# A change to a kernel

A Trainium2 kernel in raw Bass. Each change is traced through the code before it is run; then its result is given, and at the end why.

## The inputs

From the reference program:

~~~python
kernel_name = 'mk_seq_preln_d1_jaxref_r4_17151c'
_drawn_inputs = setup_inputs
def setup_inputs(seed: int=0):
    np.random.seed(seed)
    _w = jnp.asarray
    def _L0_attn_setup():
        import jax, jax.numpy as jnp
        import numpy as np
        DIM_MODEL = 512
        DQK = 64
        DV = 64
        NUM_HEADS = 32
        NUM_GROUPS = 8
        H_PER_G = NUM_HEADS // NUM_GROUPS
        ROPE_THETA = 10000.0
        RMS_EPS = 1e-06
        def _rope(x):
            d = x.shape[-1]
            s = x.shape[-2]
            inv_freq = 1.0 / ROPE_THETA ** (jnp.arange(0, d, 2, dtype=jnp.float32) / d)
            ang = jnp.arange(s, dtype=jnp.float32)[:, None] * inv_freq[None, :]
            cos, sin = (jnp.cos(ang), jnp.sin(ang))
            x1, x2 = (x[..., :d // 2], x[..., d // 2:])
            return jnp.concatenate([x1 * cos - x2 * sin, x2 * cos + x1 * sin], axis=-1)
        key = jax.random.key(seed)
        k1, k2, k3 = jax.random.split(key, 3)
        b, s = (2, 512)
        concat = NUM_HEADS * DQK + NUM_GROUPS * (DQK + DV)
        x = jax.random.normal(k1, (b, s, DIM_MODEL), dtype=jnp.float32)
        w_in = jax.random.normal(k2, (concat, DIM_MODEL), dtype=jnp.float32) * DIM_MODEL ** (-0.5)
        w_out = jax.random.normal(k3, (DIM_MODEL, NUM_HEADS * DV), dtype=jnp.float32) * (NUM_HEADS * DV) ** (-0.5)
        rms_w = jnp.ones((DIM_MODEL,), dtype=jnp.float32)
        return {'x': x, 'w_in': w_in, 'w_out': w_out, 'rms_w': rms_w}
    _L0_attn_in = _L0_attn_setup()
    def _L0_ffn_setup():
        import jax, jax.numpy as jnp
        import numpy as np
        D_MODEL = 512
        D_EXPERT = 2048
        EPS = 1e-08
        def ternary_quant(w):
            scale = jnp.mean(jnp.abs(w)) + EPS
            q = jnp.clip(jnp.round(w / scale), -1.0, 1.0) * scale
            return w + jax.lax.stop_gradient(q - w)
        key = jax.random.key(seed)
        k_x, k_up, k_gate, k_down = jax.random.split(key, 4)
        std_in = 1.0 / np.sqrt(D_MODEL)
        std_exp = 1.0 / np.sqrt(D_EXPERT)
        return {'x': jax.random.normal(k_x, (4, 512, D_MODEL), dtype=jnp.float32), 'W_up': jax.random.normal(k_up, (D_EXPERT, D_MODEL), dtype=jnp.float32) * std_in, 'W_gate': jax.random.normal(k_gate, (D_EXPERT, D_MODEL), dtype=jnp.float32) * std_in, 'W_down': jax.random.normal(k_down, (D_MODEL, D_EXPERT), dtype=jnp.float32) * std_exp}
    _L0_ffn_in = _L0_ffn_setup()
    _d = {'L0_attn_x': _L0_attn_in['x'], 'L0_attn_w_in': _L0_attn_in['w_in'], 'L0_attn_w_out': _L0_attn_in['w_out'], 'L0_attn_rms_w': _L0_attn_in['rms_w'], 'L0_ffn_W_up': _L0_ffn_in['W_up'], 'L0_ffn_W_gate': _L0_ffn_in['W_gate'], 'L0_ffn_W_down': _L0_ffn_in['W_down']}
    _x0 = _d['L0_attn_x']
    _d['L0_attn_x'] = jax.random.normal(jax.random.fold_in(jax.random.key(seed), 1), (1, 2048, 512), dtype=_x0.dtype)
    del _x0
    return _d
def setup_inputs(seed=0):
    import zlib
    import numpy as np
    out = dict(_drawn_inputs(seed))
    spreads = {'L0_attn_rms_w': (1.0, 0.6)}
    factors = {}
    for name, (base, spread) in spreads.items():
        noise = np.random.default_rng([zlib.crc32(name.encode()), seed]).standard_normal(out[name].shape)
        drawn = base * np.exp(spread * noise) if base else spread * noise
        out[name] = jnp.asarray(drawn.astype(out[name].dtype))
    for name, factor in factors.items():
        out[name] = (out[name] * factor).astype(out[name].dtype)
    return out
~~~

## The kernel

This version passes the check below. Parts that the changes do not touch are left out, as marked.

~~~python
import math
from contextlib import ExitStack
import numpy as np
import concourse.bass as bass
from concourse import mybir
F32 = mybir.dt.float32
F16 = mybir.dt.float16
BF16 = mybir.dt.bfloat16
ALU = mybir.AluOpType
ACT = mybir.ActivationFunctionType
AX = mybir.AxisListType
P = 128
S = 2048
D = 512
KT = D // P
TT = S // P
DH = 64
GROUPS = 8
HG = 4
ROPED = (HG + 1) * DH
GC = ROPED + DH
C = HG * GROUPS * DH
CT = C // P
CHUNK = 512
TPC = CHUNK // P
NCH = S // CHUNK
E = 2048
ET = E // P
NW = D * E // P
NQ = 4
QC = C // NQ
QN = NW // NQ
LN_EPS = 1e-5
RMS_EPS = 1e-6
Q_EPS = 1e-8
W_SCALE = 256.0
QK_SCALE = 0.25
SCALE = DH ** -0.5 / QK_SCALE ** 2
VU = DH + 1
VL = VU + 1
VW = VL + DH
LEAST = 3e37
def normalise(nc, x, rms_w, resid_dram, yh, yl, ident, ahead):
    x_v = x[0].rearrange("(n p) d -> p n d", p=P)
    r_v = resid_dram.rearrange("(n p) d -> p n d", p=P)
    with ExitStack() as ctx:
        sb = lambda name, shape, dt: ctx.enter_context(nc.sbuf_tensor(name, shape, dt))
        sem = lambda name: ctx.enter_context(nc.semaphore(name))
# ... lines 49 to 61 left out
        pt = ctx.enter_context(nc.psum_tensor("n_pt", [P, TPC, KT, P], F32))
# ... lines 63 to 85 left out
        def _(sp):
# ... lines 87 to 100 left out
            sp.wait_ge(z_out, 16 * NCH)
            sp.wait_ge(ahead_in, 16 * (len(ahead) - 1))
        @block.vector
        def _(dve):
# ... lines 105 to 118 left out
            def layer_norm(b):
                dve.wait_ge(rstd_ready, b + 1)
                if b >= 2:
                    dve.wait_ge(z_ready, TPC * (b - 1))
                    dve.wait_ge(ssq_ready, TPC * (b - 1))
                for t in range(TPC):
                    nc.vector.tensor_scalar(ln[:, b % 2, t, :], xin[:, b * TPC + t, :], mv[:, b % 2, t, 0:1],
                                            rstd[:, b % 2, t:t + 1], ALU.subtract, ALU.mult).then_inc(ln_ready, 1)
            statistics(0)
            layer_norm(0)
            dve.wait_ge(rmsw_in, 16)
            for b in range(NCH):
# ... lines 131 to 141 left out
                for t in range(TPC):
                    cols = slice((b * TPC + t) * P, (b * TPC + t + 1) * P)
                    dve.wait_ge(hi_ready, b * TPC + t + 1)
                    nc.vector.tensor_tensor(yl[:, :, cols], pt[:, t], yh[:, :, cols], ALU.subtract).then_inc(lo_ready, 1)
        @block.gpsimd
        def _(pool):
            def inverse_std(b):
                pool.wait_ge(var_ready, b + 1)
                nc.gpsimd.tensor_tensor(rstd[:, b % 2, :], veps[:, b % 2, :], mhalf[:, :], ALU.pow).then_inc(rstd_ready, 1)
# ... lines 151 to 165 left out
        def _(act):
            def squares(b):
                for t in range(TPC):
                    n = b * TPC + t
                    act.wait_ge(ln_ready, n + 1)
                    if n >= 2:
                        act.wait_ge(ssq_ready, n - 1)
                    nc.scalar.activation(sq[:, n % 2, :], ln[:, b % 2, t, :], ACT.Square,
                                         accum_out=ssq[:, b % 2, t:t + 1]).then_inc(ssq_ready, 1)
            squares(0)
            for b in range(NCH):
# ... lines 177 to 180 left out
                if b < NCH - 1:
                    squares(b + 1)
        @block.tensor
        def _(pe):
            pe.wait_ge(ident_in, 16)
            for n in range(TT):
                pe.wait_ge(y_ready, n + 1)
                if n >= TPC:
                    pe.wait_ge(lo_ready, n - TPC + 1)
                for k in range(KT):
                    last = nc.tensor.transpose(pt[:, n % TPC, k, :], y[:, n % TPC, k * P:(k + 1) * P], ident[:, :])
                last.then_inc(yt_ready, 1)
UNITS = NCH * HG
KEY_TILES = [TPC * (u // HG + 1) for u in range(UNITS)]
FIRST_STEP = [sum(KEY_TILES[:u]) for u in range(UNITS + 1)]
STEPS = FIRST_STEP[UNITS]
PIECES = STEPS
PV_LAG = 5
RING = 10
SBANKS = 3
SIDE = 3
OBANKS = 2
HIGH_LAG = PV_LAG + 2
LOW_OUT_LAG = PV_LAG + 3
OUT_OF_BANK_LAG = 1
SUM_LAG = 2
HI_LAG = 5
QK_LOW_LAG = 6
TILES_KEPT = 4
HEAD = 3
def step_of(i):
    u = max(w for w in range(UNITS) if FIRST_STEP[w] <= i)
    return u, i - FIRST_STEP[u]
def first_query_tile(c, j):
    return max(0, j - TPC * c)
def score_bank(i):
    return i % SBANKS if i < STEPS - 1 else 1
def bank_before(i):
    return next(p for p in range(i - 1, i - 1 - 2 * SBANKS, -1) if score_bank(p % STEPS) == score_bank(i))
EXP_AHEAD = -min(bank_before(i) for i in range(SBANKS + 1))
PIECE_SLOTS = {(0, 1): (0, 32), (0, 2): (32, 72), (0, 3): (72, 132), (1, 0): (132, STEPS)}
def opening():
    idle = [(None, None, [])] * QK_LOW_LAG
    out = [(None, ("proj", 0, t), []) for t in range(TPC)] + idle
    out += [(None, ("proj", 0, TPC + i), [(0, 0, i)]) for i in range(KEY_TILES[0])]
    out += [(None, None, [(0, u, i)]) for u in range(1, HG) for i in range(KEY_TILES[u])]
    return out
def slots():
    jobs = {}
    def place(slots, ahead, c):
        for t in range(TPC):
            jobs[slots[t * len(slots) // TPC]] = ("proj", ahead, TPC * c + t)
    place(range(4, 20), 0, 2)
    place(range(34, 58), 0, 3)
    place(range(78, 116), 1, 0)
    place(range(134, 148), 1, 1)
    pieces = {n: [] for n in range(STEPS)}
    for (ahead, c), (begin, end) in PIECE_SLOTS.items():
        chunk = [(ahead, u, i) for u in range(HG * c, HG * (c + 1)) for i in range(KEY_TILES[u])]
        for n, piece in enumerate(chunk):
            pieces[begin + n * (end - begin) // len(chunk)].append(piece)
    out = [(n, jobs.get(n), pieces[n]) for n in range(STEPS)]
    return out
OPENING = opening()
SLOTS = slots()
FINAL = [(step, job if job and not job[1] else None, [piece for piece in pieces if not piece[0]])
         for step, job, pieces in SLOTS]
LAST = []
def side_work(part):
    return [item for _, job, pieces in part
            for item in [("piece", *p) for p in pieces[:1]] + ([job] if job else []) + [("piece", *p) for p in pieces[1:]]]
OPENING_SIDE = side_work(OPENING)
SLOTS_SIDE = side_work(SLOTS)
FINAL_SIDE = side_work(FINAL)
def side_of(part):
    return OPENING_SIDE if part is OPENING else SLOTS_SIDE if part is SLOTS else FINAL_SIDE
def every_group(group):
    for g in range(GROUPS):
        group(g, g % 2, SLOTS if g < GROUPS - 1 else FINAL)
W_SPLIT = {FIRST_STEP[9] + 3 * kt: kt for kt in range(KT)}
def transfers():
    last_proj = {}
    for n, (_, job, _) in enumerate(SLOTS):
        if job:
            last_proj[job[1], job[2] // TPC] = n
    timed = []
    for c in range(NCH):
        done = (FIRST_STEP[HG * (c + 1)] + LOW_OUT_LAG + 6) % STEPS
        behind = -int(c == NCH - 1)
        timed += [(done, ("turn", c, 0, behind)), (done + 4, ("store", c, 0, behind))]
    for (ahead, c), n in last_proj.items():
        for h in range(HG):
            before = UNITS * ahead + HG * (c - 2) + h
            free = FIRST_STEP[before + 1] + 1
            wanted = next(STEPS * (ahead - a) + m for m, (_, _, pieces) in enumerate(SLOTS)
                          for a, u, i in pieces if u == HG * c + h and i == 0)
            timed.append((max(n + QK_LOW_LAG + 2, free, wanted - 6), ("hh", c, h, ahead)))
        timed.append((n + QK_LOW_LAG + 4, ("k", c, 0, ahead)))
    for n, (_, _, pieces) in enumerate(SLOTS):
        for ahead, u, i in pieces:
            if i == KEY_TILES[u] - 1:
                timed.append((n + 2.5, ("lm", *divmod(u, HG), ahead)))
    wrapped = [(n - STEPS, (*item[:3], item[3] - 1)) if n >= STEPS else (n, item) for n, item in timed]
    return [item for _, item in sorted(wrapped, key=lambda e: e[0])]
TRANSFERS = transfers()
def slot(part, n):
    return part[n] if 0 <= n < len(part) else (None, None, [])
def attention(nc, w_in_t, w_out_t, attn_dram, yh, yl, ident, consts, cos, sin, wraw, raw):
    w_v = w_in_t.rearrange("g (k p) n -> p g k n", p=P)
    out_v = attn_dram.rearrange("x (c t) p (g a) q -> x g c p t (a q)", t=TPC, g=GROUPS)
    with ExitStack() as ctx:
        sb = lambda name, shape, dt: ctx.enter_context(nc.sbuf_tensor(name, shape, dt))
        sem = lambda name: ctx.enter_context(nc.semaphore(name))
# ... lines 294 to 300 left out
        k_hl = sb("k_hl", [P, 2, S], F16)
        k_h1 = sb("k_h1", [P, 2, S], F16)
        v = sb("v", [P, 2, TT, VW], F16)
        q_hh = sb("q_hh", [P, 2, HG, CHUNK], F16)
        q_lm = sb("q_lm", [P, 2, HG, CHUNK], F16)
        mpart = sb("mpart", [P, 2, TPC, NCH], F32)
        p32 = sb("p32", [P, RING, CHUNK], F32)
        pl = sb("pl", [P, RING, CHUNK], F16)
        rden = sb("rden", [P, 2, TPC], F32)
        onorm = sb("onorm", [P, 2, TPC, DH], F32)
        o_hl = sb("o_hl", [P, 2, 2, TPC, HG, DH], F16)
        o_turn = sb("o_turn", [P, 2, 2, TPC, 2 * P], F16)
        credit = sb("credit", [P, 16], F32)
        causal = sb("causal", [P, CHUNK], BF16)
        masked = sb("masked", [P, 2, CHUNK], BF16)
        ps = ctx.enter_context(nc.psum_tensor("a_ps", [P, 8, 512], F32))
        p_high = p32[:, :, :].bitcast(BF16).rearrange("p n (c two) -> p n c two", two=2)[:, :, :, 1]
        sbank = lambda i: ps[:, score_bank(i), :]
        side_bank = lambda part, item: ps[:, SBANKS + side_of(part).index(item) % SIDE, :]
        obank = lambda u: ps[:, SBANKS + SIDE + u % OBANKS, 0:TPC * VU]
        w_out_in = sem("w_out_in")
        ones_set = sem("ones_set")
# ... lines 323 to 330 left out
        v_low = sem("v_low")
        roped_ready = sem("roped_ready")
        qk_high = sem("qk_high")
        qk_low = sem("qk_low")
        hh_in = [[sem(f"hh_in{b}{h}") for h in range(HG)] for b in range(2)]
        lm_in = [[sem(f"lm_in{b}{h}") for h in range(HG)] for b in range(2)]
        k_in = [sem(f"k_in{c}") for c in range(NCH)]
        scores_ready = sem("scores_ready")
        maxs_ready = sem("maxs_ready")
        maxs_used = sem("maxs_used")
        m_ready = sem("m_ready")
        exp_done = sem("exp_done")
        low_ready = sem("low_ready")
        pv_done = sem("pv_done")
        o_out = sem("o_out")
        o_rden = sem("o_rden")
        o_high = sem("o_high")
        o_norm = sem("o_norm")
        o_turned = [sem(f"o_turned{i}") for i in range(2)]
        o_stored = [sem(f"o_stored{i}") for i in range(2)]
        block = ctx.enter_context(nc.Block())
        def unit_part(x, u):
            c, h = divmod(u % UNITS, HG)
            return o_hl[:, c % 2, x, :, h, :]
        def wait_turned(eng, g, u):
            c, h = divmod(u % UNITS, HG)
            if h == 0 and (before := g * NCH // 2 + c // 2):
                eng.wait_ge(o_turned[c % 2], 32 * before)
        def wait_normed(eng, unit):
            if unit >= 0:
                eng.wait_ge(o_norm, unit + 1)
        @block.sync
        def _(sp):
# ... lines 364 to 368 left out
            def query_high(g, c, h, ahead):
                gg = g + ahead
                sp.wait_ge(qk_high, gg * TT + TPC * (c + 1))
                if (before := UNITS * ahead + HG * (c - 2) + h) >= 0:
                    sp.wait_ge(exp_done, g * STEPS + FIRST_STEP[before + 1] + EXP_AHEAD)
                sp.dma_start_transpose(q_hh[:, c % 2, h, :].rearrange("p (t q) -> p t q", t=TPC),
                                       qk_hi[:, c % 2, h].rearrange("p t a d -> p (t a d)")).then_inc(hh_in[c % 2][h], 16)
            def query_low(g, c, h, ahead):
                gg = g + ahead
                sp.wait_ge(qk_low, gg * TT + TPC * (c + 1) + TILES_KEPT)
                sp.wait_ge(m_ready, gg * UNITS + HG * c + h + 1)
                if (before := UNITS * ahead + HG * (c - 2) + h) >= 0:
                    sp.wait_ge(exp_done, g * STEPS + FIRST_STEP[before + 1] + EXP_AHEAD)
                sp.dma_start_transpose(q_lm[:, c % 2, h, :].rearrange("p (t q) -> p t q", t=TPC),
                                       qk_lo[:, c % 2, h].rearrange("p t a d -> p (t a d)")).then_inc(lm_in[c % 2][h], 16)
            def keys(g, c, _, ahead):
                gg, side = g + ahead, (g + ahead) % 2
                sp.wait_ge(qk_high, gg * TT + TPC * (c + 1))
                sp.wait_ge(qk_low, gg * TT + TPC * (c + 1) + TILES_KEPT)
                for to, source in ((k_h1, qk_hi), (k_hl, qk_lo)):
                    sp.dma_start_transpose(to[:, side, c * CHUNK:(c + 1) * CHUNK].rearrange("p (t q) -> p t q", t=TPC),
                                           source[:, c % 2, HG].rearrange("p t a d -> p (t a d)")).then_inc(k_in[c], 16)
            def turn_out(g, c, _, behind):
                gg = g + behind
                if gg < 0:
                    return
                use = gg * NCH // 2 + c // 2
                wait_normed(sp, gg * UNITS + HG * (c + 1) - 1)
                if use:
                    sp.wait_ge(o_stored[c % 2], 32 * use)
                for x in range(2):
                    sp.dma_start_transpose(o_turn[:, c % 2, x].rearrange("p t (a q) -> p (t a) q", q=P),
                                           o_hl[:, c % 2, x].rearrange("p t h d -> p (t h d)")).then_inc(o_turned[c % 2], 16)
            def store(g, c, _, behind):
                gg = g + behind
                if gg < 0:
                    return
                use = gg * NCH // 2 + c // 2
                sp.wait_ge(o_turned[c % 2], 32 * use + 32)
                for x in range(2):
                    sp.dma_start(out_v[x, gg, c], o_turn[:, c % 2, x]).then_inc(o_stored[c % 2], 16)
# ... lines 410 to 423 left out
            for g in range(GROUPS):
                final = g == GROUPS - 1
                if not final:
                    sp.wait_ge(w_low, (g + 1) * KT)
                    load_w(g + 1)
                sp.wait_ge(exp_done, g * STEPS + EXP_AHEAD)
                for kind, c, *arg in TRANSFERS:
                    if final and arg[1] == 1:
# ... lines 432 to 443 left out
            for c in range(NCH):
                sp.wait_ge(k_in[c], 32 * GROUPS)
        @block.tensor
        def _(pe):
            pe.wait_ge(ones_set, 2)
            def group(g, par, part):
                def side_read(kind, ahead, *arg):
                    if kind == "piece":
                        pe.wait_ge(maxs_used, (g + ahead) * PIECES + FIRST_STEP[arg[0]] + arg[1] + 1)
                    else:
                        pe.wait_ge(v_low, (g + ahead) * TT + arg[0] + 1)
                def take_bank(*item):
                    r = side_of(part).index(item)
                    if r >= SIDE:
                        side_read(*side_of(part)[r - SIDE])
                    elif part is not OPENING:
                        side_read("piece", 0, HG - 1, KEY_TILES[HG - 1] - 1)
                    return side_bank(part, item)
                def project(ahead, t):
                    if t == 0:
                        pe.wait_ge(w_low, (g + ahead + 1) * KT)
                    bank = take_bank("proj", ahead, t)
                    tok = slice(t * P, (t + 1) * P)
                    passes = [(yh, wh), (yh, wl), (yl, wh)]
                    for kt in range(KT):
                        for n, (a, b) in enumerate(passes):
                            last = nc.tensor.matmul(bank[:, 0:GC], a[:, kt, tok], b[:, kt, :],
                                                    start=(kt == 0 and n == 0), stop=(kt == KT - 1 and n == 2))
                    last.then_inc(misc_ready, 1)
                def max_piece(ahead, u, i):
                    c, h = divmod(u, HG)
                    t, kk = divmod(i, c + 1)
                    if i == 0:
                        pe.wait_ge(hh_in[c % 2][h], 16 * (2 * (g + ahead) + c // 2 + 1))
                        if h == 0:
                            pe.wait_ge(k_in[c], 32 * (g + ahead + 1))
                    bank = take_bank("piece", ahead, u, i)
                    width = CHUNK if kk < c else (t + 1) * P
                    nc.tensor.matmul(bank[:, 0:width], q_hh[:, c % 2, h, t * P:(t + 1) * P],
                                     k_hl[:, par ^ ahead, kk * CHUNK:kk * CHUNK + width], start=True, stop=True)\
                        .then_inc(maxs_ready, 1)
                def scores(i, ahead=0):
                    gg, side = g + ahead, par ^ ahead
                    u, j = step_of(i)
                    c, h = divmod(u, HG)
                    if j == 0:
                        pe.wait_ge(lm_in[c % 2][h], 16 * (2 * gg + c // 2 + 1))
                    pe.wait_ge(exp_done, gg * STEPS + bank_before(i) + 1 + EXP_AHEAD)
                    r = first_query_tile(c, j)
                    diag = j >= TPC * c
                    keys = slice(j * P, (j + 1) * P)
                    out = sbank(i)[:, r * P:CHUNK]
                    nc.tensor.matmul(out, k_hl[:, side, keys], q_hh[:, c % 2, h, r * P:CHUNK], start=True, stop=False)
                    last = nc.tensor.matmul(out, k_h1[:, side, keys], q_lm[:, c % 2, h, r * P:CHUNK],
                                            start=False, stop=not diag)
                    if diag:
                        last = nc.tensor.matmul(sbank(i)[:, r * P:(r + 1) * P], big, mask_kq, start=False, stop=True)
                    last.then_inc(scores_ready, 1)
                def values(i):
                    u, j = step_of(i)
                    c = u // HG
                    if j == 0 and g * UNITS + u >= OBANKS:
                        pe.wait_ge(o_out, g * UNITS + u + 1 - OBANKS)
                    pe.wait_ge(exp_done, g * STEPS + i + 1 + EXP_AHEAD)
                    pe.wait_ge(low_ready, g * STEPS + i + 1)
                    for t in range(first_query_tile(c, j), TPC):
                        o = obank(u)[:, t * VU:(t + 1) * VU]
                        weights = p_high[:, i % RING, t * P:(t + 1) * P]
                        nc.tensor.matmul(o, weights, v[:, par, j, 0:VU], start=(j == 0 and t == 0), stop=False,
                                         skip_group_check=True)
                        nc.tensor.matmul(o[:, 0:DH], weights, v[:, par, j, VL:VW], start=False, stop=False,
                                         skip_group_check=True)
                        last = nc.tensor.matmul(o, pl[:, i % RING, t * P:(t + 1) * P], v[:, par, j, 0:VU],
                                                start=False, stop=(j == TPC * c + t), skip_group_check=True)
                    last.then_inc(pv_done, 1)
                for step, job, pieces in part:
                    if step is not None and step >= HEAD:
                        scores(step)
                    for piece in pieces[:1]:
                        max_piece(*piece)
                    used = step - PV_LAG if step is not None else -1
                    starts_unit = used in FIRST_STEP
                    if used >= 0 and not starts_unit:
                        values(used)
                    if job:
                        project(*job[1:])
                    for piece in pieces[1:]:
                        max_piece(*piece)
                    if starts_unit:
                        values(used)
                if part is not OPENING:
                    for i in range(STEPS - PV_LAG, STEPS):
                        if i >= STEPS - HEAD and part is SLOTS:
                            scores(i - (STEPS - HEAD), ahead=1)
                        values(i)
                else:
                    for i in range(HEAD):
                        scores(i)
            group(0, 0, OPENING)
            every_group(group)
        @block.scalar
        def _(act):
            act.wait_ge(ones_set, 2)
            def group(g, par, part):
                def weights_high(ahead, kt):
                    if kt == 0:
                        act.wait_ge(w_loaded, (g + ahead + 1) * 16)
                    nc.scalar.activation(wh[:, kt, :], wraw[:, kt, :], ACT.Copy, scale=W_SCALE).then_inc(w_high, 1)
                def exps(i, ahead=0):
                    gg = g + ahead
                    u, j = step_of(i)
                    r = first_query_tile(u // HG, j)
                    act.wait_ge(scores_ready, gg * STEPS + i + 1)
                    if i >= RING or ahead:
                        act.wait_ge(pv_done, gg * STEPS + i - RING + 1)
                    nc.scalar.activation(p32[:, i % RING, r * P:CHUNK], sbank(i)[:, r * P:CHUNK], ACT.Exp,
                                         scale=SCALE).then_inc(exp_done, 1)
                def qk_high_part(ahead, t):
                    (c, tt), gg = divmod(t, TPC), g + ahead
                    act.wait_ge(roped_ready, gg * TT + t + 1)
                    if tt == 0 and (ahead or c >= 2):
                        for h in range(HG):
                            act.wait_ge(hh_in[c % 2][h], 16 * (2 * gg + c // 2))
                        act.wait_ge(k_in[(c - 2) % NCH], 32 * (gg + (c >= 2)))
                    turned = rope_a[:, t % TILES_KEPT]
                    nc.scalar.activation(qk_hi[:, c % 2, 0:HG, tt], turned[:, 0:HG].unsqueeze(2).broadcast_to([P, HG, 2, DH]),
                                         ACT.Copy)
                    nc.scalar.activation(qk_hi[:, c % 2, HG, tt, 0, :], turned[:, HG], ACT.Copy)
                    nc.scalar.activation(qk_lo[:, c % 2, HG, tt, 1, :], turned[:, HG], ACT.Copy).then_inc(qk_high, 1)
                def unit_high(u):
                    if g * UNITS + u < 0:
                        return
                    act.wait_ge(o_out, g * UNITS + u + 1)
                    wait_turned(act, g, u)
                    nc.scalar.activation(unit_part(0, u), onorm[:, u % 2], ACT.Copy).then_inc(o_high, 1)
                if part is OPENING:
                    for kt in range(KT):
                        weights_high(0, kt)
                for n in range(len(part) + 1):
                    step = slot(part, n)[0]
                    if job := slot(part, n - HI_LAG)[1]:
                        qk_high_part(*job[1:])
                    if step is not None:
                        if step >= HEAD:
                            exps(step)
                        if step in W_SPLIT and part is SLOTS:
                            weights_high(1, W_SPLIT[step])
                    if step is not None and step - HIGH_LAG in FIRST_STEP:
                        unit_high(FIRST_STEP.index(step - HIGH_LAG) - 1)
                for i in range(HEAD if part in (OPENING, SLOTS) else 0):
                    exps(i, ahead=int(part is SLOTS))
                if part is LAST:
# ... lines 596 to 600 left out
        def _(dve):
            nc.vector.memset(v[:, :, :, DH:DH + 1], 1.0).then_inc(ones_set, 1)
            nc.vector.memset(causal[:, 0:CHUNK - P], 0.0)
            nc.vector.tensor_scalar(causal[:, CHUNK - P:CHUNK], mask_qk, LEAST / 3e4, None, ALU.mult).then_inc(causal_set, 1)
            dve.wait_ge(causal_set, 1)
            for n, (s, ahead) in enumerate(((qk_low, TILES_KEPT), (exp_done, EXP_AHEAD),
                                             (w_loaded, 16))):
                nc.vector.memset(credit[:, n:n + 1], 0.0).then_inc(s, ahead)
            nc.vector.memset(credit[:, 15:16], 0.0).then_inc(ones_set, 1)
            def group(g, par, part):
                def weights_low(ahead, kt):
                    dve.wait_ge(w_high, (g + ahead) * KT + kt + 1)
                    nc.vector.scalar_tensor_tensor(wl[:, kt, :], wraw[:, kt, :], W_SCALE, wh[:, kt, :], ALU.mult,
                                                   ALU.subtract).then_inc(w_low, 1)
                def reduce_piece(ahead, u, i):
                    gg, (c, h), n = g + ahead, divmod(u, HG), FIRST_STEP[u] + i
                    t, kk = divmod(i, c + 1)
                    width = CHUNK if kk < c else (t + 1) * P
                    dve.wait_ge(maxs_ready, gg * PIECES + n + 1)
                    bank = side_bank(part, ("piece", ahead, u, i))[:, 0:width]
                    if kk < c:
                        nc.vector.reduce_max(mpart[:, u % 2, t, kk:kk + 1], bank, AX.X).then_inc(maxs_used, 1)
                    else:
                        if ahead or n >= 2:
                            dve.wait_ge(maxs_used, gg * PIECES + n - 1)
                        nc.vector.tensor_tensor_reduce(masked[:, n % 2, 0:width], bank, causal[:, CHUNK - width:CHUNK], 1.0, -LEAST,
                                                       ALU.add, ALU.max, mpart[:, u % 2, t, kk:kk + 1]).then_inc(maxs_used, 1)
                    if i < KEY_TILES[u] - 1:
                        return
                    dve.wait_ge(maxs_used, gg * PIECES + n + 1)
                    if ahead or c >= 2:
                        dve.wait_ge(lm_in[c % 2][h], 16 * (2 * gg + c // 2))
                    nc.vector.reduce_max(qk_lo[:, c % 2, h, :, 1, 0:1].rearrange("p t a -> p (t a)"),
                                         mpart[:, u % 2, :, 0:c + 1], AX.X).then_inc(m_ready, 1)
                def out_of_bank(ahead, t):
                    gg, side, b = g + ahead, par ^ ahead, t % TILES_KEPT
                    bank = side_bank(part, ("proj", ahead, t))
                    halves = bank[:, 0:ROPED].rearrange("p (h a d) -> p h a d", h=HG + 1, a=2)
                    by_half = lambda a: a.rearrange("p (a d) -> p a d", a=2).unsqueeze(1).broadcast_to([P, HG + 1, 2, DH // 2])
                    roped = lambda a: a[:, b].rearrange("p h (a d) -> p h a d", a=2)
                    dve.wait_ge(misc_ready, gg * TT + t + 1)
                    dve.wait_ge(qk_low, gg * TT + t + 1)
                    nc.vector.tensor_scalar(v[:, side, t, 0:DH], bank[:, ROPED:GC], 1.0 / W_SCALE, None,
                                            ALU.mult).then_inc(v_high, 1)
                    nc.vector.tensor_tensor(roped(rope_a), halves, by_half(cos[:, t, :]), ALU.mult)
                    nc.vector.tensor_tensor(roped(rope_b), halves[:, :, ::-1, :], by_half(sin[:, t, :]), ALU.mult)\
                        .then_inc(rope_parts, 1)
                    dve.wait_ge(v_high, gg * TT + t + 1)
                    nc.vector.scalar_tensor_tensor(v[:, side, t, VL:VW], bank[:, ROPED:GC], 1.0 / W_SCALE,
                                                   v[:, side, t, 0:DH], ALU.mult, ALU.subtract).then_inc(v_low, 1)
                def unit_out(u):
                    by_tile = obank(u).rearrange("p (t w) -> p t w", w=VU)
                    dve.wait_ge(pv_done, g * STEPS + FIRST_STEP[u + 1])
                    wait_normed(dve, g * UNITS + u - 2)
                    nc.vector.reciprocal(rden[:, u % 2, :].unsqueeze(2), by_tile[:, :, DH:DH + 1]).then_inc(o_rden, 1)
                    dve.wait_ge(o_rden, g * UNITS + u + 1)
                    nc.vector.tensor_tensor(onorm[:, u % 2], by_tile[:, :, 0:DH],
                                            rden[:, u % 2, :].unsqueeze(2).broadcast_to([P, TPC, DH]),
                                            ALU.mult).then_inc(o_out, 1)
                if part is OPENING:
                    for kt in range(KT):
                        weights_low(0, kt)
                for n in range(len(part) + 1):
                    step, _, pieces = slot(part, n - 1)
                    for piece in pieces[:1]:
                        reduce_piece(*piece)
                    if step is not None and step - PV_LAG in FIRST_STEP[1:]:
                        unit_out(FIRST_STEP.index(step - PV_LAG) - 1)
                    for piece in pieces[1:]:
                        reduce_piece(*piece)
                    if step is not None:
                        if step in W_SPLIT and part is SLOTS:
                            weights_low(1, W_SPLIT[step])
                    if job := slot(part, n - OUT_OF_BANK_LAG)[1]:
                        out_of_bank(*job[1:])
                if part in (SLOTS, FINAL):
                    unit_out(UNITS - 1)
            group(0, 0, OPENING)
            every_group(group)
        @block.gpsimd
        def _(pool):
            nc.gpsimd.memset(qk_lo[:, :, 0:HG, :, 1, :], 0.0).then_inc(rows_set, 1)
            nc.gpsimd.memset(qk_hi[:, :, HG, :, 1, 1:DH], 0.0).then_inc(rows_set, 1)
            nc.gpsimd.memset(qk_hi[:, :, HG, :, 1, 0:1], -1.0).then_inc(rows_set, 1)
            pool.wait_ge(ones_set, 2)
            def group(g, par, part):
                def low_part(i, ahead=0):
                    u, j = step_of(i)
                    r = first_query_tile(u // HG, j)
                    cols = slice(r * P, CHUNK)
                    pool.wait_ge(exp_done, (g + ahead) * STEPS + i + 1 + EXP_AHEAD)
                    nc.gpsimd.tensor_tensor(pl[:, i % RING, cols], p32[:, i % RING, cols], p_high[:, i % RING, cols],
                                            ALU.subtract).then_inc(low_ready, 1)
                def rope_sum(ahead, t):
                    b = t % TILES_KEPT
                    pool.wait_ge(rope_parts, (g + ahead) * TT + t + 1)
                    nc.gpsimd.tensor_tensor(rope_a[:, b], rope_a[:, b], rope_b[:, b], ALU.add).then_inc(roped_ready, 1)
                def qk_low_part(ahead, t):
                    (c, tt), gg = divmod(t, TPC), g + ahead
                    pool.wait_ge(qk_high, gg * TT + t + 1)
                    if tt == 0 and (ahead or c >= 2):
                        for h in range(HG):
                            pool.wait_ge(lm_in[c % 2][h], 16 * (2 * gg + c // 2))
                        pool.wait_ge(k_in[(c - 2) % NCH], 32 * (gg + (c >= 2)))
                    nc.gpsimd.tensor_tensor(qk_lo[:, c % 2, :, tt, 0, :], rope_a[:, t % TILES_KEPT], qk_hi[:, c % 2, :, tt, 0, :],
                                            ALU.subtract).then_inc(qk_low, 1)
                def unit_low(u):
                    if g * UNITS + u < 0:
                        return
                    pool.wait_ge(o_high, g * UNITS + u + 1)
                    wait_turned(pool, g, u)
                    nc.gpsimd.tensor_tensor(unit_part(1, u), onorm[:, u % 2], unit_part(0, u), ALU.subtract).then_inc(o_norm, 1)
                for n in range(len(part) + 2):
                    step = slot(part, n - 1)[0]
                    if step is not None:
                        if step >= HEAD:
                            low_part(step)
                        if step - LOW_OUT_LAG in FIRST_STEP:
                            unit_low(FIRST_STEP.index(step - LOW_OUT_LAG) - 1)
                    if job := slot(part, n - SUM_LAG)[1]:
                        rope_sum(*job[1:])
                    if job := slot(part, n - QK_LOW_LAG)[1]:
                        qk_low_part(*job[1:])
                for i in range(HEAD if part in (OPENING, SLOTS) else 0):
                    low_part(i, ahead=int(part is SLOTS))
                if part is LAST:
                    unit_low(-1)
            group(0, 0, OPENING)
            every_group(group)
            group(GROUPS, 0, LAST)
def output_projection(nc, raw, ffn_t, ident, attn_dram, resid_dram, tern, scale, x2, xh, xl):
# ... lines 732 to 734 left out
    with ExitStack() as ctx:
        sb = lambda name, shape, dt: ctx.enter_context(nc.sbuf_tensor(name, shape, dt))
        sem = lambda name: ctx.enter_context(nc.semaphore(name))
# ... lines 738 to 752 left out
        ps = ctx.enter_context(nc.psum_tensor("p_ps", [P, 4, 512], F32))
# ... lines 754 to 784 left out
        COMPARED = [range(0, NQ), range(NQ, 2 * NQ)]
        def chunks(eng, steps):
            with eng.Fori(0, NCH - 2) as c:
                steps(c, True, True, True)
            steps(NCH - 2, True, False, True)
            steps(NCH - 1, False, False, False)
        @block.sync
        def _(sp):
            def load_att(n, b):
                for x in range(2):
                    sp.dma_start(att[:, b, x], a_v[:, x, bass.ds(n, 1)].rearrange("p a k q -> p (a k) q")).then_inc(att_in[b], 16)
            def load_z(c):
                tiles = bass.ds(c * TPC, TPC)
                sp.dma_start(x2[:, tiles, :], r_v[:, tiles, :]).then_inc(z_in, 16)
            def load_raw(m, q):
                sp.wait_ge(raw_used, 2 * NQ * m + 2 * q + 2)
                sp.dma_start(raw_q(q), f_v[:, bass.ds(m, 1), q * QN:(q + 1) * QN].rearrange("p a n -> p (a n)"))\
                    .then_inc(raw_in[q], 16)
# ... lines 803 to 821 left out
        @block.tensor
        def _(pe):
            def project(c, t, q):
                b = t % 2
                if q == 0:
                    pe.wait_ge(att_in[b], c * (32 * TPC // 2) + 32 * (t // 2) + 32)
                for k in range(4 * q, 4 * q + 4):
                    for j, (x, w) in enumerate([(0, wh), (0, wl), (1, wh)]):
                        last = nc.tensor.matmul(ybank(b), att[:, b, x, k, :], w[:, k, :], start=(k == 0 and j == 0),
                                                stop=(k == CT - 1 and j == 2))
                if q == NQ - 1:
                    last.then_inc(y_ready, 1)
            pe.wait_ge(ones_set, 1)
            for q in range(NQ):
                pe.wait_ge(raw_used, 2 * q + 2)
                project(0, 0, q)
            def steps(c, quantise, load_next, full):
                for t in range(TPC):
                    i = c * TPC + t
                    for q in range(NQ):
# ... lines 842 to 845 left out
                        if quantise and t == 2 and q == 2:
                            pe.wait_ge(totalled, c + 1)
                            nc.tensor.matmul(abank[:, 0:1], ones[:, :], total[:, bass.ds(c, 1)], start=True,
                                             stop=True).then_inc(spread, 1)
                    pe.wait_ge(ln_ready, i + 1)
                    pe.wait_ge(ln_low, i + 1)
                    for k in range(KT):
                        last = nc.tensor.transpose(lbank[:, k * P:(k + 1) * P], ln[:, k * P:(k + 1) * P], ident[:, :])
# ... lines 854 to 860 left out
            def steps(c, quantise, load_next, full):
                for t in range(TPC):
                    i = c * TPC + t
                    act.wait_ge(ln_turned, i + 2)
                    nc.scalar.activation(xh[:, :, bass.ds(i * P, P)], by_tile(lbank), ACT.Copy).then_inc(ln_high, 1)
                    if quantise and t < 2:
                        for q in (2 * t, 2 * t + 1):
                            act.wait_ge(raw_in[q], 16 * c + 16)
                            nc.scalar.activation(tern[:, bass.ds(c, 1), q * QN:(q + 1) * QN]
                                                 .rearrange("p a n -> p (a n)"), raw_q(q), ACT.Abs,
                                                 accum_out=sums[:, bass.ds(c, 1), q:q + 1]
                                                 .rearrange("p a n -> p (a n)")).then_inc(summed, 1)
            chunks(act, steps)
        @block.vector
        def _(dve):
# ... lines 876 to 880 left out
            for q in range(NQ):
                dve.wait_ge(w_high, q + 1)
                nc.vector.scalar_tensor_tensor(wl[:, 4 * q:4 * q + 4, :], by_tile(raw_q(q)), W_SCALE,
                                               wh[:, 4 * q:4 * q + 4, :], ALU.mult, ALU.subtract).then_inc(raw_used, 2)
            dve.wait_ge(z_in, 16)
            def layer_norm(i, b):
# ... lines 887 to 896 left out
                dve.wait_ge(aggr, i + 1)
                nc.vector.tensor_scalar(veps[:, :], mv[:, 1:2], LN_EPS, None, ALU.add).then_inc(var_ready, 1)
                dve.wait_ge(ln_turned, i + 1)
                dve.wait_ge(rstd_ready, i + 1)
                nc.vector.tensor_scalar(ln[:, :], tile, mv[:, 0:1], rstd[:, :], ALU.subtract,
                                        ALU.mult).then_inc(ln_ready, 1)
            def x_low(i):
                cols = bass.ds(i * P, P)
                dve.wait_ge(ln_high, i + 1)
                nc.vector.tensor_tensor(xl[:, :, cols], by_tile(lbank), xh[:, :, cols], ALU.subtract).then_inc(ln_low, 1)
            def tern_scale(c):
                m = bass.ds(c, 1)
                dve.wait_ge(spread, c + 1)
                nc.vector.tensor_scalar(scale[:, m], abank[:, 0:1], 1.0 / (D * E), Q_EPS,
                                        ALU.mult, ALU.add).then_inc(scaled, 1)
                dve.wait_ge(scaled, 3 * c + 1)
                for side, sign in enumerate((0.5, -0.5)):
                    nc.vector.tensor_scalar(half[:, m, side:side + 1].rearrange("p a n -> p (a n)"), scale[:, m],
                                            sign, None, ALU.mult).then_inc(scaled, 1)
                dve.wait_ge(scaled, 3 * c + 3)
            def compare(c, r):
                n = 2 * NQ * c + r
                limit = lambda side: half[:, bass.ds(c, 1), side:side + 1].rearrange("p a n -> p (a n)")
                dve.wait_ge(tern_ready, n + 1)
                nc.vector.tensor_scalar(below[:, r % 2, :], raw_h(r), limit(1), None, ALU.is_lt)
                compared = nc.vector.tensor_scalar(tern_h(c, r), raw_h(r), limit(0), None, ALU.is_gt)
                compared.then_inc(raw_used, 1)
# ... lines 924 to 943 left out
            def steps(c, quantise, load_next, full):
                m = bass.ds(c, 1)
                for t in range(TPC):
                    pool.wait_ge(var_ready, c * TPC + t + 1)
                    nc.gpsimd.tensor_tensor(rstd[:, :], veps[:, :], mhalf[:, :], ALU.pow).then_inc(rstd_ready, 1)
                    if quantise and t >= 2:
                        for r in COMPARED[t - 2]:
                            pool.wait_ge(raw_used, 2 * NQ * (c + 1) + r + 1)
                            nc.gpsimd.tensor_tensor(tern_h(c, r), tern_h(c, r), below[:, r % 2, :], ALU.subtract)\
                                .then_inc(tern_ready, 1)
            chunks(pool, steps)
def feed_forward(nc, tern, scale, x2, xh, xl, out):
# ... lines 956 to 959 left out
    with ExitStack() as ctx:
        sb = lambda name, shape, dt: ctx.enter_context(nc.sbuf_tensor(name, shape, dt))
        sem = lambda name: ctx.enter_context(nc.semaphore(name))
# ... lines 963 to 968 left out
        ps = ctx.enter_context(nc.psum_tensor("f_ps", [P, 8, 512], F32))
# ... lines 970 to 984 left out
        def _(sp):
            with sp.Fori(0, TT) as i:
                sp.wait_ge(res_ready, i + 3)
                sp.dma_start(o_v[:, bass.ds(i, 1), :], x2[:, bass.ds(i, 1), :]).then_inc(res_out, 16)
            sp.wait_ge(res_out, 16 * TT)
        @block.tensor
        def _(pe):
            def product(bank, w, c, e):
                for k in range(KT):
                    for x in (xh, xl):
                        last = nc.tensor.matmul(bank, w[:, k, e * P:(e + 1) * P], x[:, k, bass.ds(c * CHUNK, CHUNK)],
                                                start=(k == 0 and x is xh), stop=(k == KT - 1 and x is xl))
                return last
            def up_and_gate(c, e):
                pe.wait_ge(silu_ready, c * ET + e + 1)
                product(ubank(e), up, c, e).then_inc(up_ready, 1)
                pe.wait_ge(hid_ready, c * ET + e + 1)
                product(gbank(e), gate, c, e).then_inc(gate_ready, 1)
            def chunk(c, full):
                for e in range(1, ET):
                    up_and_gate(c, e)
                if full:
                    up_and_gate(c + 1, 0)
                pe.wait_ge(h_low, c * ET + ET + 2)
                for t in range(TPC):
                    pe.wait_ge(res_ready, c * TPC + t + 1)
                    for e in range(ET):
                        for h in (hh, hl):
# ... lines 1013 to 1020 left out
        def _(act):
            with act.Fori(0, NCH) as c:
                for e in range(ET):
                    n = c * ET + e
                    act.wait_ge(up_ready, n + 1)
                    act.wait_ge(hid_ready, n + 1)
                    nc.scalar.activation(silu[:, e % 2, :], ubank(e), ACT.Silu, scale=scale[:, 0:1])\
                        .then_inc(silu_ready, 1)
        @block.vector
        def _(dve):
# ... lines 1031 to 1033 left out
            def hidden(c, e):
                n = c * ET + e
                dve.wait_ge(silu_ready, n + 3)
                dve.wait_ge(gate_ready, n + 1)
                dve.wait_ge(h_low, n + 1)
                nc.vector.tensor_tensor(hid[:, e % 2, :], silu[:, e % 2, :], gbank(e), ALU.mult).then_inc(hid_ready, 1)
            def high(c, e):
                dve.wait_ge(hid_ready, c * ET + e + 3)
                nc.vector.tensor_copy(hh[:, e, :], hid[:, e % 2, :]).then_inc(h_high, 1)
            def result(c, t):
                i = c * TPC + t
                tile = x2[:, bass.ds(i, 1), :].rearrange("p a d -> p (a d)")
                dve.wait_ge(down_ready, i + 1)
                nc.vector.scalar_tensor_tensor(tile, dbank(t), sgd[:, :], tile, ALU.mult, ALU.add)\
                    .then_inc(res_ready, 1)
            def chunk(c, full):
                for e in range(1, ET):
                    hidden(c, e)
                    high(c, e - 1)
                high(c, ET - 1)
                if full:
                    hidden(c + 1, 0)
                for t in range(TPC):
                    result(c, t)
# ... lines 1058 to 1063 left out
        def _(pool):
            with pool.Fori(0, NCH) as c:
                for e in range(ET):
                    pool.wait_ge(h_high, c * ET + e + 1)
                    nc.gpsimd.tensor_tensor(hl[:, e, :], hid[:, e % 2, :], hh[:, e, :], ALU.subtract).then_inc(h_low, 1)
def build(nc, x, w_in_t, w_out_t, rms_w, ffn_t, cos_dram, sin_dram, ident_dram, half_consts, out):
    resid = nc.dram_tensor("resid_scratch", (S, D), F32, kind="Internal").ap()
    attn = nc.dram_tensor("attn_scratch", (2, TT, P, CT, P), F16, kind="Internal").ap()
    with nc.sbuf_tensor("raw", [P, NW], F32) as raw, nc.sbuf_tensor("ident_sb", [P, P], F32) as ident:
        with ExitStack() as ctx:
            sb = lambda name, shape, dt: ctx.enter_context(nc.sbuf_tensor(name, shape, dt))
# ... lines 1075 to 1087 left out
        with ExitStack() as ctx:
            sb = lambda name, shape, dt: ctx.enter_context(nc.sbuf_tensor(name, shape, dt))
# ... lines 1090 to 1096 left out
def shape_constants():
    inv_freq = (np.float32(1.0) / np.float32(10000.0) ** (np.arange(0, DH, 2, dtype=np.float32) / np.float32(DH)))
    ang = np.arange(S, dtype=np.float32)[:, None] * inv_freq.astype(np.float32)[None, :]
    cos, sin = np.cos(ang).astype(np.float32), np.sin(ang).astype(np.float32)
    big = np.float16(30000.0)
    key, query = np.arange(P)[:, None], np.arange(P)[None, :]
    half = np.stack([np.eye(P), np.eye(P) * big, np.where(key > query, -big, 0), np.where(query > key, -big, 0)], axis=1)
    unit = np.float32(QK_SCALE / W_SCALE)
    return (np.concatenate([cos, cos], 1) * unit, np.concatenate([-sin, sin], 1) * unit, np.eye(P, dtype=np.float32),
            half.astype(np.float16))
def kernel(L0_attn_x, L0_attn_w_in, L0_attn_w_out, L0_attn_rms_w, L0_ffn_W_up, L0_ffn_W_gate, L0_ffn_W_down):
# ... lines 1108 to 1122 left out
    args = [nc.dram_tensor(n, a.shape, mybir.dt.from_np(a.dtype), kind="ExternalInput").ap() for n, a in arrays.items()]
    out = nc.dram_tensor("out", (1, S, D), F32, kind="ExternalOutput").ap()
# ... lines 1125 to 1127 left out
~~~

## The check

Each version is built for the chip and then run in the instruction-level simulator with its race detector on. The run must end, and the outputs must be finite and agree with the reference within bounds. A version can fail by a data race, a semaphore race, a deadlock, NaN or inf, wrong values, a read of memory that it has not written, or a refusal by the build. The simulator fills memory that was never written with NaN and refuses most reads of bytes that still belong to an earlier tile.

## Change 1, to the kernel above

~~~diff
--- before.py
+++ after.py
@@ -197,8 +197,9 @@
 PIECES = STEPS
 PV_LAG = 5
 RING = 10
-SBANKS = 3
-SIDE = 3
+SBANKS = 2
+SIDE = 4
+BATCH = 4
 OBANKS = 2
 HIGH_LAG = PV_LAG + 2
 LOW_OUT_LAG = PV_LAG + 3
@@ -222,8 +223,9 @@
 def opening():
     idle = [(None, None, [])] * QK_LOW_LAG
     out = [(None, ("proj", 0, t), []) for t in range(TPC)] + idle
-    out += [(None, ("proj", 0, TPC + i), [(0, 0, i)]) for i in range(KEY_TILES[0])]
-    out += [(None, None, [(0, u, i)]) for u in range(1, HG) for i in range(KEY_TILES[u])]
+    first = [(0, u, i) for u in range(HG) for i in range(KEY_TILES[u])]
+    out += [(None, ("proj", 0, TPC + i), first[BATCH * i:BATCH * i + BATCH]) for i in range(TPC)]
+    out += [(None, None, first[i:i + BATCH]) for i in range(BATCH * TPC, len(first), BATCH)]
     return out
 def slots():
     jobs = {}
@@ -237,8 +239,8 @@
     pieces = {n: [] for n in range(STEPS)}
     for (ahead, c), (begin, end) in PIECE_SLOTS.items():
         chunk = [(ahead, u, i) for u in range(HG * c, HG * (c + 1)) for i in range(KEY_TILES[u])]
-        for n, piece in enumerate(chunk):
-            pieces[begin + n * (end - begin) // len(chunk)].append(piece)
+        for n in range(0, len(chunk), BATCH):
+            pieces[begin + n * (end - begin) // len(chunk)] += chunk[n:n + BATCH]
     out = [(n, jobs.get(n), pieces[n]) for n in range(STEPS)]
     return out
 OPENING = opening()
@@ -247,8 +249,7 @@
          for step, job, pieces in SLOTS]
 LAST = []
 def side_work(part):
-    return [item for _, job, pieces in part
-            for item in [("piece", *p) for p in pieces[:1]] + ([job] if job else []) + [("piece", *p) for p in pieces[1:]]]
+    return [item for _, job, pieces in part for item in [("piece", *p) for p in pieces] + ([job] if job else [])]
 OPENING_SIDE = side_work(OPENING)
 SLOTS_SIDE = side_work(SLOTS)
 FINAL_SIDE = side_work(FINAL)
@@ -470,18 +471,20 @@
                             last = nc.tensor.matmul(bank[:, 0:GC], a[:, kt, tok], b[:, kt, :],
                                                     start=(kt == 0 and n == 0), stop=(kt == KT - 1 and n == 2))
                     last.then_inc(misc_ready, 1)
-                def max_piece(ahead, u, i):
+                def max_batch(batch):
+                    ahead, u, i = batch[0]
                     c, h = divmod(u, HG)
-                    t, kk = divmod(i, c + 1)
                     if i == 0:
                         pe.wait_ge(hh_in[c % 2][h], 16 * (2 * (g + ahead) + c // 2 + 1))
                         if h == 0:
                             pe.wait_ge(k_in[c], 32 * (g + ahead + 1))
-                    bank = take_bank("piece", ahead, u, i)
-                    width = CHUNK if kk < c else (t + 1) * P
-                    nc.tensor.matmul(bank[:, 0:width], q_hh[:, c % 2, h, t * P:(t + 1) * P],
-                                     k_hl[:, par ^ ahead, kk * CHUNK:kk * CHUNK + width], start=True, stop=True)\
-                        .then_inc(maxs_ready, 1)
+                    banks = [take_bank("piece", *piece) for piece in batch]
+                    for (_, _, i), bank, keys, rows in zip(batch, banks, (k_h1, k_hl) * (BATCH // 2), (slice(0, DH), slice(DH, P)) * (BATCH // 2)):
+                        t, kk = divmod(i, c + 1)
+                        width = CHUNK if kk < c else (t + 1) * P
+                        nc.tensor.matmul(bank[:, 0:width], q_hh[rows, c % 2, h, t * P:(t + 1) * P],
+                                         keys[rows, par ^ ahead, kk * CHUNK:kk * CHUNK + width], start=True, stop=True)\
+                            .then_inc(maxs_ready, 1)
                 def scores(i, ahead=0):
                     gg, side = g + ahead, par ^ ahead
                     u, j = step_of(i)
@@ -519,16 +522,14 @@
                 for step, job, pieces in part:
                     if step is not None and step >= HEAD:
                         scores(step)
-                    for piece in pieces[:1]:
-                        max_piece(*piece)
+                    for n in range(0, len(pieces), BATCH):
+                        max_batch(pieces[n:n + BATCH])
                     used = step - PV_LAG if step is not None else -1
                     starts_unit = used in FIRST_STEP
                     if used >= 0 and not starts_unit:
                         values(used)
                     if job:
                         project(*job[1:])
-                    for piece in pieces[1:]:
-                        max_piece(*piece)
                     if starts_unit:
                         values(used)
                 if part is not OPENING:
@@ -662,12 +663,10 @@
                         weights_low(0, kt)
                 for n in range(len(part) + 1):
                     step, _, pieces = slot(part, n - 1)
-                    for piece in pieces[:1]:
+                    for piece in pieces:
                         reduce_piece(*piece)
                     if step is not None and step - PV_LAG in FIRST_STEP[1:]:
                         unit_out(FIRST_STEP.index(step - PV_LAG) - 1)
-                    for piece in pieces[1:]:
-                        reduce_piece(*piece)
                     if step is not None:
                         if step in W_SPLIT and part is SLOTS:
                             weights_low(1, W_SPLIT[step])
~~~

### Trace

1. The diff, hunk by hunk.
- Constants: `SBANKS` goes 3 to 2, `SIDE` 3 to 4, and `BATCH = 4` is new. This touches the score and side banks of `ps` and, through `bank_before`, `EXP_AHEAD`.
- `opening()`: pieces go four to a slot. The number of opening slots changes.
- `slots()`: pieces are placed in batches.
- `side_work`: all pieces of a slot come before its job.
- `max_piece` becomes `max_batch`: it takes all banks first, then issues four half-height matmuls that read `k_h1` rows 0-63 or `k_hl` rows 64-127, with matching `q_hh` rows.
- PE loop and DVE loop: pieces precede the job and `unit_out`.

2. Banks. Total use is 2 + 4 + 2 = 8, which fits `[P, 8, 512]`. `KEY_TILES` is 4, 8, 12, 16 for each four units, so `STEPS` = 4·40 = 160. `score_bank(159)` = 1, the same as 159 % 2. `bank_before(0)` = -2, `bank_before(1)` = -1 and `bank_before(2)` = 0, so `EXP_AHEAD` = 2. The credit memset raises `exp_done` by that same constant. `scores(2)` in the opening waits for 0 + 1 + 2 = 3, which is credit plus `exps(0)`. Act runs `exps(0)` once `scores(0)` is done. This closes.

3. Batches. Every `KEY_TILES` value is a multiple of 4, so a batch never spans two units, and `batch[0]` with `i == 0` carries the unit's `hh_in` wait. `take_bank` for item r waits on item r - 4, which is never in the same batch. Piece-before-job order matches in `side_work`, PE and DVE. This closes inside one part.

4. New operands. Does `k_h1` rows 0-63 hold the key high part? `qk_hi[:, c % 2, HG, tt, 0, :]` is a copy of `turned[:, HG]`, and `keys` transposes it into `k_h1`. `k_hl` rows 64-127 come from `qk_lo[..., HG, tt, 1, :]`, also the high part. Both halves of `q_hh` are the query high part, by the broadcast over 2. Each piece is thus high·high, and the low key term is dropped.

The row maximum only shifts the exponent. Numerator and denominator use the same shift, so the values hold. `pe.wait_ge(k_in[c], 32 * (g + ahead + 1))` counts both transposes, so `k_h1` is written before the read. Start partitions 0 and 64 are legal row tiles. The Trainium skill's PSUM page forbids different row tiles in one bank at once; the four pieces go to four different banks. This closes.

5. Opening length, by hand. Slots 0-3 hold proj 0..3, and slots 4-9 are the six `idle` ones. `first` has 4·4 = 16 pieces. Slots 10-13 hold proj 4..7, each with four pieces. The last line is `range(16, 16, 4)`, which is empty. The new length is 14. Before, it was 4 + 6 + 4 + 12 = 26, and the 12 trailing slots gave the lagging stages room.

6. Do the lagging stages still reach proj 4..7 (slots 10-13)?
- DVE: `range(len(part) + 1)` gives n up to 14. `slot(part, n - OUT_OF_BANK_LAG)` reaches slot 13, so `out_of_bank(0, 7)` is issued.
- Pool `rope_sum`: n runs to 15 and the lag is 2, so slot 13 is reached.
- Act `qk_high_part`: n runs to 14, and `slot(part, n - HI_LAG)` with 5 reaches slot 9. Proj 4..7 are missed.
- Pool `qk_low_part`: n runs to 15 and the lag is 6, so it reaches slot 9. Proj 4..7 are missed.

Could the next group pick them up? `every_group` calls `group(0, 0, SLOTS)`, where `slot(part, n - HI_LAG)` indexes only `SLOTS` and returns `(None, None, [])` for negative n. `SLOTS` jobs begin with `place(range(4, 20), 0, 2)`, tile 8. The hidden Act lines 596-600 sit after `if part is LAST`, below the loop that calls `qk_high_part`. So `qk_high_part` and `qk_low_part` are never issued for tiles 4-7 of group 0.

7. Semaphore values after the opening. `qk_high` = 4, from tiles 0-3. `qk_low` = 4 credit + 4 = 8. The opening's own end is satisfied. `query_high` for chunk 0 needs `qk_high` ≥ 4, `query_low` needs `qk_low` ≥ 0 + 4 + 4 = 8, and `m_ready` comes from all 16 pieces, reduced by n = 14. `scores(0..2)` can therefore run.

8. First trip of `SLOTS`. `PIECE_SLOTS[(0, 1)]` = (0, 32) puts unit 4's first batch in slot 0. There c = 1, h = 0, i = 0, and PE waits `hh_in[1][0]` ≥ 16·(0 + 0 + 1) = 16. That increment comes only from `query_high` with c = 1 or c = 3, whose first wait is `qk_high` ≥ 0·16 + 4·2 = 8 at c = 1 and more at c = 3. The value is 4. The opening's SP lines are left out, but every issue of that transfer goes through this wait if it uses `query_high`.

9. Can `qk_high` ever rise? The next increment is `qk_high_part(0, 8)`, at Act n = 9 in `SLOTS`. Before it, Act runs `exps(3)`, which waits `scores_ready` ≥ 4. PE issues `scores(3)` only at step 3, behind the stuck slot-0 batch.

A second, independent cycle needs no hidden SP line. `out_of_bank(0, 8)` waits `qk_low` ≥ 9. The value is 8, and the next increment is `qk_low_part(0, 8)`, which waits `qk_high` ≥ 9. That needs `roped_ready` ≥ 9, which needs `rope_parts` ≥ 9 from `out_of_bank(0, 8)` itself. The cycle closes on printed lines alone.

10. Remaining places. The last item of `OPENING_SIDE` is now proj 7 (r = 23, side bank 3), while the first four `SLOTS` items wait only on unit 3's last piece through `maxs_used`. DVE's `v_low` read of that bank comes after that reduction. The first `SLOTS` item in that bank is piece 3 of the batch, whose matmul is issued after the stuck `hh_in` wait. That possible overwrite is not reached.

11. Weighing. The operands, bank counts and batching hold. The shortened opening drops the high and low splits of tiles 4-7, and both cycles hold on every schedule. The unordered bank reuse in step 10 lies behind the stuck wait, so it ranks second. The forecast is a run, or a build, that stops with PE, Act, DVE and Pool waiting on each other early in group 0.

Verdict before the run: it deadlocks (chance of passing: 3 in 100).

### Result

The version deadlocked.

~~~text
DeadlockException: Deadlock detected!
simulate(): machine quiescent with 21 timeline(s) still parked — deadlock:
  core 0 I-1849: parked on SemWait { wait: SyncWait { sync_type: semaphore, id: 144, ant_name: Some("hh_in10"), wait_mode: sem_ge_imm, wait_value: Some(16), wait_reg: None }, receive_overhead_ns: 12 }
  core 0 I-26336: parked on SemWait { wait: SyncWait { sync_type: semaphore, id: 160, ant_name: Some("scores_ready"), wait_mode: sem_ge_imm, wait_value: Some(4), wait_reg: None }, receive_overhead_ns: 8 }
  core 0 I-31190: parked on SemWait { wait: SyncWait { sync_type: semaphore, id: 161, ant_name: Some("maxs_ready"), wait_mode: sem_ge_imm, wait_value: Some(17), wait_reg: None }, receive_overhead_ns: 7 }
  core 0 I-36124: parked on SemWait { wait: SyncWait { sync_type: semaphore, id: 164, ant_name: Some("exp_done"), wait_mode: sem_ge_imm, wait_value: Some(6), wait_reg: None }, receive_overhead_ns: 35 }
[cut]
~~~

## Trying a fix

Steps 6 and 8 found it: the shortened opening leaves `hh_in10` below PE's 16, hence Act at `scores_ready` 4, DVE at `maxs_ready` 17, Pool at `exp_done` 6; the rest is cut. Appended `idle` restores the lag; batches shifted one slot also mend step 10.

~~~diff
--- before.py
+++ after.py
@@ -225,6 +225,7 @@
     out = [(None, ("proj", 0, t), []) for t in range(TPC)] + idle
     first = [(0, u, i) for u in range(HG) for i in range(KEY_TILES[u])]
-    out += [(None, ("proj", 0, TPC + i), first[BATCH * i:BATCH * i + BATCH]) for i in range(TPC)]
-    out += [(None, None, first[i:i + BATCH]) for i in range(BATCH * TPC, len(first), BATCH)]
+    out += [(None, ("proj", 0, TPC + i), first[BATCH * (i - 1):BATCH * i] if i else []) for i in range(TPC)]
+    out += [(None, None, first[i:i + BATCH]) for i in range(BATCH * (TPC - 1), len(first), BATCH)]
+    out += idle
     return out
 def slots():
~~~

The opening has 21 slots, so lags 5 and 6 reach slot 13 and `qk_high` reaches 8, `qk_low` 12. Projection 7 becomes side item 19; piece 15, item 23, waits for its `v_low`, and the last four items are pieces. The risk is the left-out SP opening: batching moved unit 3's `lm` transfer from 160.5, which wrapped, to 155.5, which does not. A pass is somewhat likelier than not. Chance of passing: 64 in 100.

The patched version passed the check.

The run confirms that the opening now drains; the patched version was not run on a chip. The patch cures the fault and keeps four-piece batches. It gives up the pairing of the first batch with projection 4. Of the 21 slots, 18 would do for both lags. The appended `idle` was not run without the batch shift, so step 10's overwrite is not proven by a run. That the left-out SP opening issues unit 3's `lm` transfer for group 0 rests on the pass, not on a printed line.

## Why change 1 failed

The deciding rule comes from the code: job work fetched through `slot` whose lag runs past the last trip of its part's loop is never issued, because `slot` does not look back into an earlier part. Before the change, the 12 trailing piece slots let both lags drain. A chip would hang too (not run), since the next instruction that raises `qk_high` stands in Act's program behind the parked `exps(3)`.

The trace in hindsight. The forecast was right. Step 6 decided it, with steps 5, 7 and 8 supplying the numbers; these hold. The result removes the doubt that left-out SP or Act lines supply the missing work; SP's own wait is not among the printed messages, and the `qk_high` 8 that both `keys` and `query_high` wait for at c = 1 is read from their code. Step 9's second cycle was not what stopped DVE: it parked earlier, on its wait for the first reduction of unit 4. That cycle follows from the code but was not shown by the run. Step 10's side-bank reuse was not reached in the failing run. In the patched version the opening's last four side items are pieces, one in each side bank, so the printed wait on unit 3's last piece covers all four.

To carry over. When a change shortens or reorders a list that several engines walk with fixed lags, recompute for each lag whether the loop's last trip still reaches the last job. Slots after the last job may be its drain, whatever else they carry.
